# A change to a kernel

A Trainium2 kernel in raw Bass. Each change is traced through the code before it is run; then its result is given, and at the end why.

## The inputs

From the reference program:

~~~python
kernel_name = 'mk_seq_preln_d2_jaxref_r8_522aa0'
~~~

The reference program's inputs, by name, type and shape:

~~~text
L0_attn_encodings: float32 [32, 256, 128]
L0_attn_attn_W: float32 [128, 384]
L0_attn_attn_b: float32 [384]
L0_attn_out_W: float32 [128, 128]
L0_attn_out_b: float32 [128]
L0_ffn_gate: float32 [128, 8]
L0_ffn_W1: float32 [8, 128, 256]
L0_ffn_b1: float32 [8, 256]
L0_ffn_W2: float32 [8, 256, 128]
L0_ffn_b2: float32 [8, 128]
L1_attn_qkv_w: float32 [128, 384]
L1_attn_qkv_b: float32 [384]
L1_attn_out_w: float32 [128, 128]
L1_attn_out_b: float32 [128]
L1_ffn_gate_kernel: float32 [128, 8]
L1_ffn_w0_kernel: float32 [8, 128, 256]
L1_ffn_w1_kernel: float32 [8, 128, 256]
L1_ffn_wo_kernel: float32 [8, 256, 128]
~~~

## The kernel

This version passes the check below. Parts that the changes do not touch are left out, as marked.

~~~python
from contextlib import ExitStack
import concourse.bass as bass
from concourse import mybir
ALU = mybir.AluOpType
ACT = mybir.ActivationFunctionType
AX = mybir.AxisListType
F32 = mybir.dt.float32
F32R = mybir.dt.float32r
BF16 = mybir.dt.bfloat16
P = 128
D = 128
SEQ = 256
TILES = SEQ // P
HEADS = 16
HD = D // HEADS
GROUPS = 4
SLOTS = HEADS // GROUPS
EXPERTS = 8
HID = 256
CHUNKS = HID // P
EPS = 1e-5
SCALE = float(HD) ** -0.5
FILL = -10000.0
FLOOR = -FILL / SCALE
NEG = -1e30
RING = 3
VG, VC = 137, 32
VW = GROUPS * VG
HIDS = 4
ATTN_SLOTS, FFN_SLOTS = 12, 8
AHEAD = 7
UNITS = 3 * GROUPS
class Batch:
    def __init__(self, least, loop, count):
        self.exists = least >= 0 and least < count
        self.past = least >= count
        self.least = min(least, count - 1) if loop is None else least
        self.number = self.least if loop is None else loop * RING + least
        self.ring = self.least % RING
        self.turn = self.least // RING if loop is None else loop + least // RING
# ... lines 41 to 57 left out
    def start(back):
        return Batch(-back, None, count)
    for layer, (attention, prepare, feed_forward) in enumerate(blocks):
        def with_attention(i, slot):
            if i == count + 2 and slot < FFN_SLOTS:
                feed_forward(start, slot)
            if i == count + 3 and slot < FFN_SLOTS:
                prepare(slot)
        def with_feed_forward(i, slot):
            if i == count and slot < AHEAD:
                blocks[layer + 1][0](start, slot)
        pipeline(eng, count, 4, ATTN_SLOTS, attention, AHEAD if layer else 0, with_attention)
        pipeline(eng, count, 2, FFN_SLOTS, feed_forward, FFN_SLOTS, with_feed_forward if layer == 0 else None)
def build(nc, w, x_dram, out_dram):
    BATCHES = x_dram.shape[0]
    with ExitStack() as ctx:
        def sb(name, shape, dt=F32):
            return ctx.enter_context(nc.sbuf_tensor(name, shape, dt))
        def sem(name):
            return ctx.enter_context(nc.semaphore(name))
        X = sb("X", [P, BATCHES * TILES, D])
        kz = sb("kz", [P, RING, HEADS, SEQ], F32R)
        q_stack = sb("q_stack", [P, RING, GROUPS, SEQ], F32R)
# ... lines 81 to 84 left out
        xt_hi = sb("xt_hi", [P, RING, SEQ], F32R)
        xt_lo = sb("xt_lo", [P, RING, SEQ], F32R)
# ... lines 87 to 92 left out
        neg_max = sb("neg_max", [P, RING, 3, HEADS])
        neg_m = sb("neg_m", [P, RING, TILES, HEADS])
        m_pad = sb("m_pad", [P, TILES, P], F32R)
# ... lines 96 to 99 left out
        o_rows = sb("o_rows", [P, 2, SEQ])
        o_sum = sb("o_sum", [P, TILES * SLOTS, GROUPS, HD + 1])
        o_rden = sb("o_rden", [P, TILES * SLOTS * GROUPS])
        o_norm = sb("o_norm", [P, TILES, D])
        o_t = sb("o_t", [P, SEQ])
        ident = sb("ident", [P, P])
        mask = sb("mask", [P, P])
        later = sb("later", [P, 2, P])
        up_part = sb("up_part", [P, EXPERTS, HID], F32R)
# ... lines 109 to 130 left out
        raw_up2 = sb("raw_up2", [P, EXPERTS // 2, HID])
        q_flat = q_stack[:, :, :, :].rearrange("p a b c -> p (a b c)")
        k_flat = halves[:, :, :, :].rearrange("p a b c -> p (a b c)")
        s_flat = up_part[:, :, :].rearrange("p e h -> p (e h)")
        p_flat = probs[:, :, :, :].rearrange("p a b c -> p (a b c)")
        def up_w(k, part, e):
            if k and part:
                flat, at = (q_flat, k_flat)[e // 4], EXPERTS + e % 4
            else:
                flat, at = (k_flat if k else (q_flat, s_flat)[part]), e
            return flat[:, at * HID:(at + 1) * HID]
        def up_raw(k, e):
            return raw_up[:, e, :] if k == 0 else (raw_up2[:, e, :] if e < EXPERTS // 2 else rest2[:, e - EXPERTS // 2, :])
        rest2 = p_flat[:, 0:EXPERTS // 2 * HID].rearrange("p (e h) -> p e h", h=HID)
        hid = p_flat[:, EXPERTS * HID:(EXPERTS + HIDS * CHUNKS) * HID].rearrange("p (a c t) -> p a c t", a=HIDS, c=CHUNKS)
        silu = p_flat[:, (EXPERTS + HIDS * CHUNKS) * HID:(EXPERTS + HIDS * CHUNKS + 2 * CHUNKS) * HID].rearrange("p (a c t) -> p a c t", a=2, c=CHUNKS)
        ps = ctx.enter_context(nc.psum_tensor("ps", [P, 8, 512], F32))
        BS, BT, BO, BA, BB, BR = (0, 1), (2, 3), 4, 5, 6, 7
        U0, U1, BYS, BTR, BG = (2, 3), (4, 7), ((1, 4), (1, 5)), 6, 0
        names = """ln_mv rstd_ok xn_ok t_ps xt_hi_ok xt_lo_ok qk_ps qk_hi_ok qk_lo_ok q_zero
            v_ps v_ok s_ps s_max m_ok mt_ps m_rep st_ps p_exp p_sel pv_ok o_rows_ok ot_ps o_norm_ok
            t2_ps o_t_ok y_ps x_ok u_ps c_ok cu_ok os_ok b_ok st_ok ag_ok nm_ok mh_ok rd_ok""".split()
        S = {n: sem("a_" + n) for n in names + ["r_ok"]}
        fnames = """ln_mv rstd_ok xn_ok t_ps xt_hi_ok xt_lo_ok lg_ps t_ok e_ok g_ok gt_ps gr_ok y9_ps y9_ok
            up_ps silu_ok hid_ok y_ps x_ok st_ok ag_ok top""".split()
        F = {n: sem("f_" + n) for n in fnames}
        stacks_in = [sem(f"stacks_in{r}") for r in range(RING)]
        x_first, x_rest = sem("x_first"), sem("x_rest")
        w_attn = [sem("w_attn0"), sem("w_attn1")]
        w_raw_in = [sem("w_raw_in0"), sem("w_raw_in1")]
        w_gate_in, w_ffn_in, w_split = sem("w_gate_in"), sem("w_ffn_in"), sem("w_split")
        up_in, up2_in, rest2_in, up_hi, up_split = sem("up_in"), sem("up2_in"), sem("rest2_in"), sem("up_hi"), sem("up_split")
        masks_ok, consts_dve, kz_ok = sem("masks_ok"), sem("consts_dve"), sem("kz_ok")
# ... lines 164 to 169 left out
        def after(eng, s, b, per, count, base):
            if b.exists:
                eng.wait_ge(s, b.number * per + (base * per + count))
            elif b.past:
                eng.wait_ge(s, b.number * per + (base * per + per))
        STACK_DMAS = 3 * SLOTS + 3
        def stacks_done(eng, b, layer):
            if b.exists:
                eng.wait_ge(stacks_in[b.ring], (b.turn + (layer * TURNS[b.ring] + 1)) * (16 * STACK_DMAS))
        def tiles(b):
            return X[:, bass.ds(b.number * TILES, TILES), :]
        def one_tile(b, t):
            return X[:, b.number * TILES + t, :]
        def v_view(r, kt, n):
            return v_pad[:, r, kt, :].rearrange("p (g x) -> p g x", g=GROUPS)[:, :, 0:SLOTS * VC]\
                .rearrange("p g (c y) -> p g c y", c=SLOTS)[:, :, :, 0:n]
        TURNS = [(BATCHES - r + RING - 1) // RING for r in range(RING)]
        TOP = 15
        FIRST = 4
# ... lines 189 to 191 left out
        def _(sp):
# ... lines 193 to 205 left out
            def load_up(dst, up, signal):
                sp.dma_start(dst[:, :, :], up.rearrange("e d h -> d e h")).then_inc(signal, 16)
            def load_down(layer):
                sp.dma_start(w_down[:, :, :, :], w["down"][layer].rearrange("e (c p) d -> p e c d", p=P)).then_inc(w_ffn_in, 16)
# ... lines 210 to 213 left out
            def sp_queries(b, part):
                sp.dma_start(q_stack[32 * part:32 * part + 32, b.ring, :, :].bitcast(F32), halves[:, b.ring, 2 * (part == 1), :].bitcast(F32))\
                  .then_inc(stacks_in[b.ring], 16)
            for layer in range(2):
# ... lines 218 to 243 left out
                else:
                    sp.wait_ge(S["pv_ok"], BATCHES * GROUPS * 2)
                    load_up(rest2, w["up"][1][1][EXPERTS // 2:], rest2_in)
            for b in range(0, BATCHES, 4):
# ... lines 248 to 251 left out
        def _(pool):
            done = [0]
            def link(ins):
                done[0] += 1
                ins.then_inc(pool_chain, 1)
                pool.wait_ge(pool_chain, done[0])
# ... lines 258 to 278 left out
            def parts(layer):
                base = layer * BATCHES
                def rstd_of(b, M):
                    after(pool, M["ln_mv"], b, 1, 1, base)
                    ins = nc.gpsimd.tensor_tensor(rstd[:, :], var_eps[:, :], minus_half[:, :], ALU.pow)
                    if M is F:
                        ins.then_inc(F["rstd_ok"], 1)
                    else:
                        ins.then_inc(S["r_ok"], 1)
                        after(pool, S["r_ok"], b, 1, 1, base)
                        pool.sem_inc(pool_passed)
                        for t in range(TILES):
                            ins = nc.gpsimd.tensor_scalar(x_shift[:, t:t + 1], mv[:, t, 0:1], -1.0, rstd[:, t:t + 1], ALU.mult, ALU.mult)
                        ins.then_inc(S["rstd_ok"], 1)
                def select_unit(b, g, kind):
                    after(pool, S["p_exp"], b, UNITS, 3 * g + kind + 1, base)
                    pool.sem_inc(pool_passed)
                    view = probs[:, g, :, (kind - 1) * SEQ:(kind - 1) * SEQ + P]
                    nc.gpsimd.affine_select(out=view, in_=view, compare_op=ALU.is_ge, fill=0.0, base=0,
                                            pattern=[[0, SLOTS], [1, P]], channel_multiplier=-1).then_inc(S["p_sel"], 1)
                def attention(at, slot):
                    b0, b2, b3, b4 = at(0), at(2), at(3), at(4)
                    if slot == 0 and b0.exists:
                        rstd_of(b0, S)
                    if slot == 2 and b0.exists:
                        after(pool, S["xn_ok"], b0, 1, 1, base)
                        if b0.least == 0 and layer == 0:
                            pool.wait_ge(b_out_ok, 2)
                        nc.gpsimd.tensor_tensor(tiles(b0), tiles(b0), b_out[:, layer, :].unsqueeze(1).broadcast_to([P, TILES, D]),
                                                ALU.add).then_inc(S["b_ok"], 1)
                    if slot == 7 and b0.exists:
                        if layer and b0.least == 0:
                            pool.wait_ge(F["y_ps"], BATCHES * EXPERTS)
                        after(pool, S["st_ps"], at(RING), UNITS, UNITS, base)
                        pool.sem_inc(pool_passed)
                        nc.gpsimd.memset(q_stack[:, b0.ring, :, :].bitcast(F32), 0.0).then_inc(S["q_zero"], 1)
                    if slot == 2 and b4.exists and layer == 0:
                        after(pool, S["rd_ok"], b4, 1, 1, base)
                        nc.gpsimd.tensor_tensor(o_norm[:, :, :].rearrange("p t (h r) -> p (t h) r", r=HD), o_sum[:, :, :, :].rearrange("p a g r -> p (a g) r")[:, :, 0:HD],
                                                o_rden[:, :].unsqueeze(2).broadcast_to([P, TILES * HEADS, HD]), ALU.mult).then_inc(S["o_norm_ok"], 1)
                    b, u = (b2, slot - 9) if slot >= 9 else (b3, slot + 3)
                    if b.exists and u % 3:
                        select_unit(b, u // 3, u % 3)
                def feed_forward(at, slot):
                    b0 = at(0)
                    if slot == 0 and b0.exists:
                        rstd_of(b0, F)
                    if slot == 6 and b0.exists:
                        after(pool, F["t_ok"], b0, 1, 1, base)
                        nc.gpsimd.tensor_tensor(gt["e"][:, :, :], base_e[:, :, :], gt["t"][:, :, :], ALU.pow).then_inc(F["e_ok"], 1)
                return attention, lambda slot: None, feed_forward
            run(pool, BATCHES, [parts(0), parts(1)])
        @block.scalar
        def _(act):
            act.wait_ge(consts_dve, 1)
            act.wait_ge(masks_ok, 2)
            for r in range(RING - 1):
                ins = nc.scalar.activation(kz[96:P, r, :, :], one_rows[96:P, :].unsqueeze(2).broadcast_to([32, HEADS, SEQ]), ACT.Copy)
            ins.then_inc(kz_ok, 1)
            def norm_t_hi(b, M, base):
                after(act, M["t_ps"], b, 1, 1, base)
                nc.scalar.activation(xt_hi[:, b.ring, :], ps[:, BB if M is S else BTR, 0:SEQ], ACT.Copy).then_inc(M["xt_hi_ok"], 1)
            def parts(layer):
                base = layer * BATCHES
                def attention(at, slot):
                    b0, b1, b2, b3, b4 = (at(i) for i in range(5))
                    b, u = (b2, slot - 9) if slot >= 9 else (b3, slot + 3)
                    if b.exists:
                        g, kind = u // 3, u % 3
                        after(act, S["st_ps"], b, UNITS, u + 1, base)
                        p = at(3) if slot >= 9 else at(4)
                        if kind == 0:
                            after(act, S["pv_ok"], p, GROUPS, g + 1, base)
                        dst = (probs[:, g, 0:2, 0:SEQ], probs[:, g, 2:4, 0:SEQ], probs[:, g, :, SEQ:3 * P])[kind]
                        nc.scalar.activation(dst, ps[:, BT[u % 2], :].rearrange("p (c q) -> p c q", q=SEQ if kind < 2 else P), ACT.Exp, scale=SCALE)\
                          .then_inc(S["p_exp"], 1)
                    if slot == 1 and b0.exists:
                        after(act, S["rstd_ok"], b0, 1, 1, base)
                        after(act, S["t_ps"], b1, 1, 1, base)
                        for t in range(TILES):
                            ins = nc.scalar.activation(xn[:, t, :], X[:, b0.number * TILES + t, :], ACT.Identity, bias=x_shift[:, t:t + 1], scale=rstd[:, t:t + 1])
                        ins.then_inc(S["xn_ok"], 1)
                    if slot == 0 and b4.exists:
                        after(act, S["pv_ok"], b4, GROUPS, GROUPS, base)
                        after(act, S["ot_ps"], at(5), 1, 1, base)
                        nc.scalar.activation(o_rows[:, :, :].rearrange("p a t -> p (a t)"), ps[:, BO, :], ACT.Copy)\
                          .then_inc(S["o_rows_ok"], 1)
                    if slot == 2 and b1.exists:
                        after(act, S["v_ps"], b1, 1, 1, base)
                        after(act, S["pv_ok"], b4, GROUPS, GROUPS, base)
                        for t in range(TILES):
                            ins = nc.scalar.activation(v_view(b1.ring, t, HD), ps[:, BB, t * P:(t + 1) * P].rearrange("p (g c r) -> p g c r", g=GROUPS, c=SLOTS), ACT.Copy)
                        ins.then_inc(S["v_ok"], 1)
                    if slot == 5 and b4.exists:
                        after(act, S["t2_ps"], b4, 1, 1, base)
                        nc.scalar.activation(o_t[:, :], ps[:, BR, 0:SEQ], ACT.Copy).then_inc(S["o_t_ok"], 1)
                    if slot == 3 and b0.exists:
                        norm_t_hi(b0, S, base)
                    if slot == 5 and b0.exists:
                        if b0.least == 0:
                            act.wait_ge(w_attn[layer], 64)
                        after(act, S["qk_ps"], b0, 1, 1, base)
                        stacks_done(act, at(RING), layer)
                        for t in range(2):
                            ins = nc.scalar.activation(halves[:, b0.ring, t, :], ps[:, BA, t * SEQ:(t + 1) * SEQ], ACT.Identity, bias=b_qk[:, layer, t:t + 1])
                        ins.then_inc(S["qk_hi_ok"], 1)
                    if slot == 7 and b2.exists:
                        after(act, S["mt_ps"], b2, 1, 1, base)
                        after(act, S["s_ps"], b2, UNITS, UNITS, base)
                        nc.scalar.activation(q_stack[96:P, b2.ring, :, :], ps[96:P, BB, 0:SEQ].unsqueeze(1).broadcast_to([32, GROUPS, SEQ]), ACT.Copy)\
                          .then_inc(S["m_rep"], 1)
                        if layer == 0:
                            after(act, S["cu_ok"], at(2 + RING), 1, 1, base)
                            nc.scalar.activation(c_fill[:, b2.ring, :, :], neg_m[:, b2.ring, :, :], ACT.Exp, bias=fill_bias[:, :], scale=SCALE)\
                              .then_inc(S["c_ok"], 1)
                def feed_forward(at, slot):
                    b0, b1, b2 = at(0), at(1), at(2)
                    if slot == 2 and b0.exists:
                        norm_t_hi(b0, F, base)
                    if slot == 3 and b1.exists and layer == 0:
                        after(act, F["gt_ps"], b1, 1, 1, base)
                        after(act, F["y9_ps"], b2, 1, 1, base)
                        nc.scalar.activation(g_rows[:, :], ps[:, BG, 0:SEQ], ACT.Copy).then_inc(F["gr_ok"], 1)
                    if b1.exists:
                        e = slot
# ... lines 404 to 420 left out
                def prepare(e):
                    if e == 0:
                        act.wait_ge(S["pv_ok"], BATCHES * GROUPS * (layer + 1))
                        for r in range(RING):
                            act.wait_ge(stacks_in[r], 16 * STACK_DMAS * TURNS[r] * (layer + 1))
                        act.wait_ge(up_in, 16 * (layer + 1))
                        if layer:
                            act.wait_ge(up2_in, 16)
                    if e == EXPERTS // 2 and layer:
                        act.wait_ge(rest2_in, 16)
                    for k in range(1 + layer):
                        nc.scalar.activation(up_w(k, 0, e), up_raw(k, e), ACT.Copy).then_inc(up_hi, 1)
                return attention, prepare, feed_forward
            run(act, BATCHES, [parts(0), parts(1)])
        @block.tensor
        def _(pe):
            for layer in range(2):
                pe.wait_ge(w_attn[layer], 64)
                pe.wait_ge(b_v_wide, layer + 1)
                pe.wait_ge(consts_dve, 1)
                nc.tensor.matmul(ps[:, BR, layer * D:(layer + 1) * D], o_norm[:, layer, :], w_out[:, layer, :], start=True, stop=True, skip_group_check=True).then_inc(b_v_ps, 1)
            def parts(layer):
                base = layer * BATCHES
                def turn_norm(b, M, bank):
                    after(pe, M["xn_ok"], b, 1, 1, base)
                    if b.least == 0 and M is S and layer == 0:
                        pe.wait_ge(masks_ok, 1)
                    for t in range(TILES):
                        ins = nc.tensor.transpose(ps[:, bank, t * P:(t + 1) * P], xn[:, t, :], ident[:, :])
                    ins.then_inc(M["t_ps"], 1)
                def attention(at, slot):
                    b0, b1, b2, b3, b4 = (at(i) for i in range(5))
                    b, u = (b1, slot - 6) if slot >= 6 else (b2, slot + 6)
                    if b.exists:
                        g, kind = u // 3, u % 3
                        qt, kt = (0, 1, 1)[kind], (0, 0, 1)[kind]
                        if u == 0:
                            if b.least == 0 and layer == 0:
                                pe.wait_ge(kz_ok, 2)
                            stacks_done(pe, b, layer)
                        if u >= 2:
                            after(pe, S["s_max"], b, UNITS, u - 1, base)
                        else:
                            after(pe, S["s_max"], at(2), UNITS, UNITS - 1 + u, base)
                        bank = ps[:, BS[u % 2], :]
                        nc.tensor.matmul(bank, q_stack[:, b.ring, g, qt * P:(qt + 1) * P], kz[:, b.ring, g * SLOTS:(g + 1) * SLOTS, kt * P:(kt + 1) * P],
                                         start=True, stop=True, skip_group_check=True).then_inc(S["s_ps"], 1)
                    if slot == 7 and b2.exists:
                        after(pe, S["m_ok"], b2, 1, 1, base)
                        after(pe, S["xt_lo_ok"], b0, 1, 1, base)
                        for t in range(TILES):
                            ins = nc.tensor.transpose(ps[:, BB, t * P:(t + 1) * P], m_pad[:, t, :].bitcast(F32), ident[:, :])
                        ins.then_inc(S["mt_ps"], 1)
                    b, u = (b2, slot - 9) if slot >= 9 else (b3, slot + 3)
                    if b.exists:
                        g, kind = u // 3, u % 3
                        if u == 0:
                            after(pe, S["m_rep"], b, 1, 1, base)
                        if u >= 2:
                            after(pe, S["p_exp"], b, UNITS, u - 1, base)
                        else:
                            after(pe, S["p_exp"], at(3), UNITS, UNITS - 1 + u, base)
                        heads, kt = (range(2), range(2, 4), range(4))[kind], kind // 2
                        for j, c in enumerate(heads):
                            n = SEQ - kt * P
                            ins = nc.tensor.matmul(ps[:, BT[u % 2], j * n:(j + 1) * n], kz[:, b.ring, g * SLOTS + c, kt * P:(kt + 1) * P],
                                                   q_stack[:, b.ring, g, kt * P:], start=True, stop=True, skip_group_check=True)
                        ins.then_inc(S["st_ps"], 1)
                    if slot in (2, 5, 8, 11) and b3.exists:
                        g = (slot - 2) // 3
                        after(pe, S["p_sel"], b3, 2 * GROUPS, 2 * g + 2, base)
                        if g == 0:
                            after(pe, S["v_ok"], b3, 1, 1, base)
                            after(pe, S["o_rows_ok"], b4, 1, 1, base)
                        col = 0 if g < 3 else SEQ
                        for kt in range(TILES):
                            for c in range(SLOTS):
                                lo = g * P + c * VC if g < 3 else 3 * VG + c * VC
                                ins = nc.tensor.matmul(ps[32 * c:32 * c + 32, BO, col + kt * P:col + SEQ], v_pad[:, b3.ring, kt, lo:lo + 32],
                                                       probs[:, g, c, 0:SEQ] if kt == 0 else probs[:, g, c, SEQ:3 * P],
                                                       start=(kt == 0 and g in (0, 3)), stop=(kt == 1), skip_group_check=True)
                        ins.then_inc(S["pv_ok"], 1)
                    if slot == 2 and b4.exists:
                        after(pe, S["o_rows_ok"], b4, 1, 1, base)
                        after(pe, S["x_ok"], at(5), 1, 1, base)
                        for half in range(2):
                            for t in range(TILES):
                                ins = nc.tensor.transpose(ps[:, BR, (2 * half + t) * P:(2 * half + t + 1) * P], o_rows[:, half, t * P:(t + 1) * P], ident[:, :])
                        ins.then_inc(S["ot_ps"], 1)
                    if slot == 4 and b4.exists:
                        after(pe, S["o_norm_ok"], b4, 1, 1, base)
                        for t in range(TILES):
                            ins = nc.tensor.transpose(ps[:, BR, t * P:(t + 1) * P], o_norm[:, t, :], ident[:, :])
                        ins.then_inc(S["t2_ps"], 1)
                    if slot == 6 and b4.exists:
                        after(pe, S["o_t_ok"], b4, 1, 1, base)
                        for t in range(TILES):
                            ins = nc.tensor.matmul(ps[:, BR, SEQ + t * P:SEQ + (t + 1) * P], o_t[:, t * P:(t + 1) * P], w_out[:, layer, :], start=True, stop=True, skip_group_check=True)
                        ins.then_inc(S["y_ps"], 1)
                    if slot == 1 and b1.exists:
                        after(pe, S["m_rep"], b3, 1, 1, base)
                        after(pe, S["xt_lo_ok"], b1, 1, 1, base)
                        for t in range(TILES):
                            for j, (a, ww) in enumerate(((xt_hi, w_hi), (xt_lo, w_hi), (xt_hi, w_lo))):
                                ins = nc.tensor.matmul(ps[:, BB, t * P:(t + 1) * P], a[:, b1.ring, t * P:(t + 1) * P], ww[:, layer, 2, :], start=(j == 0), stop=(j == 2), skip_group_check=True)
                        ins.then_inc(S["v_ps"], 1)
                    if slot == 3 and b0.exists:
                        after(pe, S["v_ok"], b1, 1, 1, base)
                        turn_norm(b0, S, BB)
                    if slot == 5 and b0.exists:
                        after(pe, S["xt_lo_ok"], b0, 1, 1, base)
                        if b0.least == 0:
                            pe.wait_ge(w_split, 2)
                        after(pe, S["qk_lo_ok"], b1, 1, 1, base)
                        if layer == 0:
                            after(pe, S["cu_ok"], b3, 1, 1, base)
                        for t in range(2):
                            for j, (a, ww) in enumerate(((xt_hi, w_hi), (xt_lo, w_hi), (xt_hi, w_lo))):
                                ins = nc.tensor.matmul(ps[:, BA, t * SEQ:(t + 1) * SEQ], ww[:, layer, t, :], a[:, b0.ring, :], start=(j == 0), stop=(j == 2), skip_group_check=True)
                        ins.then_inc(S["qk_ps"], 1)
                    if slot == 0 and b3.exists and layer == 0:
                        if b3.least == 0:
                            pe.wait_ge(masks_ok, 5)
                        after(pe, S["v_ok"], b3, 1, 1, base)
                        after(pe, S["qk_lo_ok"], b1, 1, 1, base)
                        for t, kt, m, first in ((0, 0, 0, True), (0, 1, 1, False), (1, 1, 0, True)):
                            vv = v_view(b3.ring, kt, HD + 1)
                            ins = nc.tensor.matmul(ps[:, BA, t * 144:(t + 1) * 144], later[:, m, :], vv, start=first, stop=(kt == 1), skip_group_check=True)
                        ins.then_inc(S["u_ps"], 1)
                ups = 1 if layer == 0 else 2
                def feed_forward(at, slot):
                    b0, b1, b2 = at(0), at(1), at(2)
                    if slot == 2 and b1.exists and layer == 0:
                        after(pe, F["g_ok"], b1, 1, 1, base)
                        for t in range(TILES):
                            ins = nc.tensor.transpose(ps[:, BG, t * P:(t + 1) * P], g_pad[:, b1.ring, t, :], ident[:, :])
                        ins.then_inc(F["gt_ps"], 1)
                    if slot == 4 and b1.exists and layer == 0:
                        after(pe, F["gr_ok"], b1, 1, 1, base)
                        after(pe, F["y9_ok"], b2, 1, 1, base)
                        for t in range(TILES):
                            ins = nc.tensor.matmul(ps[:, BG, SEQ + t * P:SEQ + (t + 1) * P], g_rows[:, t * P:(t + 1) * P], b_down[:, :], start=True, stop=True, skip_group_check=True)
                        ins.then_inc(F["y9_ps"], 1)
                    if b1.exists:
                        e = slot
                        if e == 0:
                            after(pe, F["xt_lo_ok"], b1, 1, 1, base)
                        if b1.least == 0:
                            if e == 0:
# ... lines 570 to 577 left out
                        for k in range(ups):
                            bank = (U0, U1)[k][e % 2]
                            for ch in range(CHUNKS):
                                for j, (a, part) in enumerate(((xt_hi, 0), (xt_lo, 0), (xt_hi, 1))):
                                    ins = nc.tensor.matmul(ps[:, bank, ch * SEQ:(ch + 1) * SEQ], up_w(k, part, e)[:, ch * P:(ch + 1) * P], a[:, b1.ring, :], start=(j == 0), stop=(j == 2), skip_group_check=True)
                        ins.then_inc(F["up_ps"], 1)
                    b, e = (b1, slot - 2) if slot >= 2 else (b2, slot + EXPERTS - 2)
                    if b.exists:
# ... lines 586 to 590 left out
                        for t in range(TILES):
                            for ch in range(CHUNKS):
                                ins = nc.tensor.matmul(ps[:, BYS[layer][e % 2], t * P:(t + 1) * P], hid[:, e % HIDS, ch, t * P:(t + 1) * P], w_down[:, e, ch, :], start=(ch == 0), stop=(ch == 1), skip_group_check=True)
                        ins.then_inc(F["y_ps"], 1)
                    if slot == 2 and b0.exists:
# ... lines 596 to 613 left out
        def _(dve):
# ... lines 615 to 624 left out
            for r in range(RING):
                for g in range(GROUPS):
                    at = g * VG + HD
                    ins = nc.vector.memset(v_pad[:, r, :, at:at + 3 * VC + 1:VC], 1.0)
            ins.then_inc(consts_dve, 1)
            chain = [1]
            def link(ins):
                chain[0] += 1
                ins.then_inc(dve_chain, 1)
                dve.wait_ge(dve_chain, chain[0])
            for layer in range(2):
                dve.wait_ge(w_attn[layer], 64)
                nc.vector.tensor_copy(o_norm[:, layer, :], b_v[:, layer:layer + 1].broadcast_to([P, D])).then_inc(b_v_wide, 1)
                dve.wait_ge(w_raw_in[layer], 16)
                link(nc.vector.tensor_copy(w_hi[:, layer, :, :], w_raw[:, layer, :, :]))
                nc.vector.tensor_tensor(w_lo[:, layer, :, :], w_raw[:, layer, :, :], w_hi[:, layer, :, :].bitcast(F32), ALU.subtract).then_inc(w_split, 1)
            dve.wait_ge(b_v_ps, 2)
            for layer in range(2):
                nc.vector.tensor_tensor(b_out[:, layer, :], b_out[:, layer, :], ps[:, BR, layer * D:(layer + 1) * D], ALU.add).then_inc(b_out_ok, 1)
            dve.wait_ge(masks_ok, 2)
            nc.vector.tensor_copy(kz[96:P, RING - 1, :, :], one_rows[96:P, :].unsqueeze(2).broadcast_to([32, HEADS, SEQ])).then_inc(kz_ok, 1)
            def parts(layer):
                base = layer * BATCHES
                def stats_of(b, M, fill=lambda pieces: None):
                    if M is F:
                        after(dve, S["x_ok"], b, 1, 1, base)
                    elif layer:
# ... lines 652 to 656 left out
                    after(dve, M["st_ok"], b, 1, 1, base)
                    dve.sem_inc(dve_passed)
                    for t in range(TILES):
                        ins = nc.vector.bn_aggr(mv[:, t, :], stats[:, t, :])
                    ins.then_inc(M["ag_ok"], 1)
                    fill(2)
                    after(dve, M["ag_ok"], b, 1, 1, base)
                    nc.vector.tensor_scalar(var_eps[:, :], mv[:, :, 1], EPS, None, ALU.add).then_inc(M["ln_mv"], 1)
                def norm_of(b):
                    after(dve, F["rstd_ok"], b, 1, 1, base)
                    for t in range(TILES):
                        ins = nc.vector.tensor_scalar(xn[:, t, :], one_tile(b, t), mv[:, t, 0:1], rstd[:, t:t + 1], ALU.subtract, ALU.mult)
                    ins.then_inc(F["xn_ok"], 1)
                def norm_t_lo(b, M):
                    after(dve, M["xt_hi_ok"], b, 1, 1, base)
                    nc.vector.tensor_tensor(xt_lo[:, b.ring, :], ps[:, BB if M is S else BTR, 0:SEQ], xt_hi[:, b.ring, :].bitcast(F32), ALU.subtract).then_inc(M["xt_lo_ok"], 1)
                def attention(at, slot):
                    b0, b1, b2, b3, b4 = (at(i) for i in range(5))
                    b, u = (b1, slot - 6) if slot >= 6 else (b2, slot + 6)
                    g, kind = u // 3, u % 3
                    sent = [0]
                    def maximum(pieces):
                        for c in range(sent[0], pieces if b.exists else 0):
                            if c == 0:
                                if u == 0 and b.least == 0 and layer == 0:
                                    dve.wait_ge(masks_ok, 5)
                                after(dve, S["s_ps"], b, UNITS, u + 1, base)
                            if kind != 1:
                                if c == 0:
                                    dve.sem_inc(dve_passed)
                                ins = nc.vector.tensor_tensor_reduce(out=ps[:, BS[u % 2], c * P:(c + 1) * P], in0=ps[:, BS[u % 2], c * P:(c + 1) * P], in1=mask[:, :], scale=-1.0, scalar=3e38,
                                                                     op0=ALU.add, op1=ALU.min, accum_out=neg_max[:, b.ring, kind, g * SLOTS + c:g * SLOTS + c + 1])
                            elif c == 0:
                                ins = nc.vector.tensor_reduce(neg_max[:, b.ring, kind, g * SLOTS:(g + 1) * SLOTS], ps[:, BS[u % 2], :].rearrange("p (c k) -> p c k", c=SLOTS),
                                                              AX.X, ALU.max, negate=True)
                            if c == (0 if kind == 1 else SLOTS - 1):
                                ins.then_inc(S["s_max"], 1)
                        sent[0] = max(sent[0], pieces)
                    if slot == 0 and b0.exists:
                        if layer == 0 and b0.least == 0:
                            dve.wait_ge(x_first, 16)
                        if layer == 0 and b0.least == FIRST:
                            dve.wait_ge(x_rest, 16)
                        stats_of(b0, S, maximum)
                    if slot == 1 and b3.exists and layer == 0:
                        after(dve, S["u_ps"], b3, 1, 1, base)
                        after(dve, S["c_ok"], b3, 1, 1, base)
                        for t in range(TILES):
                            out = c_u[:, b3.ring, t * SLOTS:(t + 1) * SLOTS, :, :]
                            ins = nc.vector.tensor_tensor(out, ps[:, BA, t * 144:(t + 1) * 144].rearrange("p (g c r) -> p c g r", g=GROUPS, c=SLOTS),
                                                          c_fill[:, b3.ring, t, :].rearrange("p (g c) -> p c g", g=GROUPS).unsqueeze(3).broadcast_to([P, SLOTS, GROUPS, HD + 1]), ALU.mult)
                        ins.then_inc(S["cu_ok"], 1)
                    if slot == 6 and b2.exists:
                        nm, m = neg_max[:, b2.ring, :, :], neg_m[:, b2.ring, :, :]
                        after(dve, S["s_max"], b2, UNITS, UNITS, base)
                        if layer == 0:
                            after(dve, S["c_ok"], at(2 + RING), 1, 1, base)
# ... lines 714 to 720 left out
                        after(dve, S["mt_ps"], at(3), 1, 1, base)
                        nc.vector.tensor_copy(m_pad[:, :, 96:P:2], m).then_inc(S["mh_ok"], 1)
                        maximum(2)
                        after(dve, S["mh_ok"], b2, 1, 1, base)
                        nc.vector.tensor_tensor(m_pad[:, :, 97:P:2], m, m_pad[:, :, 96:P:2].bitcast(F32), ALU.subtract).then_inc(S["m_ok"], 1)
                    if slot == 7 and b0.exists:
                        after(dve, S["qk_hi_ok"], b0, 1, 1, base)
                        for t in range(2):
                            ins = nc.vector.scalar_tensor_tensor(out=halves[:, b0.ring, 2 + t, :], in0=ps[:, BA, t * SEQ:(t + 1) * SEQ], scalar=b_qk[:, layer, t:t + 1],
                                                                 in1=halves[:, b0.ring, t, :].bitcast(F32), op0=ALU.add, op1=ALU.subtract)
                        ins.then_inc(S["qk_lo_ok"], 1)
                    maximum(SLOTS)
                    if slot == 2 and b4.exists:
                        after(dve, S["ot_ps"], b4, 1, 1, base)
                        sums = [(gg, ps[:, BR, part * SEQ:(part + 1) * SEQ].rearrange("p (a b) -> p a b", b=32)[:, :, 0:(HD + 1) * n].rearrange("p a (g r) -> p a g r", g=n))
                                for part, gg, n in ((0, slice(0, 3), 3), (1, slice(3, 4), 1))]
                        rden = o_rden[:, :].rearrange("p (a g) -> p a g", g=GROUPS)
                        if layer == 0:
# ... lines 739 to 741 left out
                            after(dve, S["os_ok"], b4, 1, 1, base)
                            nc.vector.reciprocal(rden, o_sum[:, :, :, HD]).then_inc(S["rd_ok"], 1)
                        else:
                            for gg, src in sums:
# ... lines 746 to 754 left out
                    if slot == 8 and b4.exists:
                        after(dve, S["y_ps"], b4, 1, 1, base)
                        after(dve, S["b_ok"], b4, 1, 1, base)
                        nc.vector.tensor_tensor(tiles(b4), tiles(b4), ps[:, BR, SEQ:2 * SEQ].rearrange("p (t d) -> p t d", t=TILES), ALU.add).then_inc(S["x_ok"], 1)
                def prepare(e):
                    for k in range(1 + layer):
                        dve.wait_ge(up_hi, EXPERTS * layer + e * (1 + layer) + k + 1)
                        nc.vector.tensor_tensor(up_w(k, 1, e), up_raw(k, e), up_w(k, 0, e).bitcast(F32), ALU.subtract).then_inc(up_split, 1)
                def feed_forward(at, slot):
                    b0, b1, b2 = at(0), at(1), at(2)
# ... lines 765 to 785 left out
                    if slot == 0 and b0.exists:
                        if b0.least == 0 and layer == 0:
                            dve.wait_ge(w_gate_in, 64)
                            link(nc.vector.tensor_copy(gate_hi[:, :, :], gate_raw[:, :, :]))
                            nc.vector.tensor_tensor(gate_lo[:, :, :], gate_raw[:, :, :], gate_hi[:, :, :].bitcast(F32), ALU.subtract).then_inc(w_split, 1)
                        stats_of(b0, F)
                    if slot == 1 and b0.exists:
# ... lines 793 to 798 left out
                def top_two(b, part):
                    count = [(0, 5, 11)[part]]
                    def chained(ins):
                        count[0] += 1
                        ins.then_inc(F["top"], 1)
                        after(dve, F["top"], b, TOP, count[0], base)
                    def wide(s):
                        return s[:, :].unsqueeze(2).broadcast_to([P, TILES, EXPERTS])
                    def first_of(hot, key, mk, se):
                        chained(nc.vector.tensor_tensor(gt[key][:, :, :], gt[hot][:, :, :], rank[:, :, :], ALU.mult))
                        chained(nc.vector.tensor_reduce(gs[mk][:, :], gt[key][:, :, :], AX.X, ALU.max))
                        chained(nc.vector.tensor_tensor(gt[se][:, :, :], gt[key][:, :, :], wide(gs[mk]), ALU.is_equal))
                    if part == 0:
                        logits = ps[:, BG, 0:TILES * EXPERTS].rearrange("p (t e) -> p t e", t=TILES)
                        after(dve, F["lg_ps"], b, 1, 1, base)
                        chained(nc.vector.tensor_reduce(gs["v1"][:, :], logits, AX.X, ALU.max))
                        nc.vector.tensor_tensor(gt["t"][:, :, :], logits, wide(gs["v1"]), ALU.subtract).then_inc(F["t_ok"], 1)
                        after(dve, F["t_ok"], b, 1, 1, base)
                        chained(nc.vector.tensor_scalar(gt["hot"][:, :, :], gt["t"][:, :, :], 0.0, None, ALU.is_ge))
# ... lines 818 to 824 left out
                        chained(nc.vector.tensor_tensor(gt["both"][:, :, :], gt["sel1"][:, :, :], gt["sel2"][:, :, :], ALU.add))
# ... lines 826 to 833 left out
def kernel(**inputs):
# ... lines 835 to 839 left out
    def dram(name, a):
        a = _np.ascontiguousarray(a)
        arrays[name] = a
        return nc.dram_tensor(name, a.shape, mybir.dt.from_np(a.dtype), kind="ExternalInput").ap()
    i = {k: _np.asarray(v) for k, v in inputs.items()}
    w0, w1 = i["L0_attn_attn_W"], i["L1_attn_qkv_w"]
    b0, b1 = i["L0_attn_attn_b"], i["L1_attn_qkv_b"]
    def columns(a):
        return _np.concatenate([a[:, 0:2].transpose(0, 1, 2, 4, 3).reshape(len(a), 2, D), a[:, 2:3].transpose(0, 1, 3, 2, 4).reshape(len(a), 1, D)], 1)
# ... lines 849 to 863 left out
    out = nc.dram_tensor("out", x.shape, F32, kind="ExternalOutput").ap()
# ... lines 865 to 868 left out
~~~

## The check

Each version is built for the chip and then run in the instruction-level simulator with its race detector on. The run must end, and the outputs must be finite and agree with the reference within bounds. A version can fail by a data race, a semaphore race, a deadlock, NaN or inf, wrong values, a read of memory that it has not written, or a refusal by the build. The simulator fills memory that was never written with NaN and refuses most reads of bytes that still belong to an earlier tile. The race detector takes semaphore waits and drains, with what follows from them, as order. Queue order serves between TensorE's matmuls and transposes, except in the row-tile case below; on another engine it does not order a compute instruction's write after an earlier compute instruction's read, whatever the distance. It also counts as data races, when nothing orders them, two engines on one PSUM bank and 32-partition quadrant, reads included; two matmuls from different row tiles of one tiling mode into one bank and quadrant; and two Pool instructions in which different Q7 cores both read or both write the same 16 partitions, the cores being counted from each operand's start partition. A wait on an engine's compute instruction covers its earlier compute instructions. Most reads of SBUF or PSUM bytes last written under another tensor's name are refused, padding included.

## Change 1, to the kernel above

~~~diff
--- before.py
+++ after.py
@@ -145,7 +145,7 @@
         hid = p_flat[:, EXPERTS * HID:(EXPERTS + HIDS * CHUNKS) * HID].rearrange("p (a c t) -> p a c t", a=HIDS, c=CHUNKS)
         silu = p_flat[:, (EXPERTS + HIDS * CHUNKS) * HID:(EXPERTS + HIDS * CHUNKS + 2 * CHUNKS) * HID].rearrange("p (a c t) -> p a c t", a=2, c=CHUNKS)
         ps = ctx.enter_context(nc.psum_tensor("ps", [P, 8, 512], F32))
-        BS, BT, BO, BA, BB, BR = (0, 1), (2, 3), 4, 5, 6, 7
+        BS, BT, BO, BA, BR = (0, 1, 6), (2, 3), 4, 5, 7
         U0, U1, BYS, BTR, BG = (2, 3), (4, 7), ((1, 4), (1, 5)), 6, 0
         names = """ln_mv rstd_ok xn_ok t_ps xt_hi_ok xt_lo_ok qk_ps qk_hi_ok qk_lo_ok q_zero
             v_ps v_ok s_ps s_max m_ok mt_ps m_rep st_ps p_exp p_sel pv_ok o_rows_ok ot_ps o_norm_ok
@@ -337,7 +337,7 @@
             ins.then_inc(kz_ok, 1)
             def norm_t_hi(b, M, base):
                 after(act, M["t_ps"], b, 1, 1, base)
-                nc.scalar.activation(xt_hi[:, b.ring, :], ps[:, BB if M is S else BTR, 0:SEQ], ACT.Copy).then_inc(M["xt_hi_ok"], 1)
+                nc.scalar.activation(xt_hi[:, b.ring, :], ps[:, BA if M is S else BTR, 0:SEQ], ACT.Copy).then_inc(M["xt_hi_ok"], 1)
             def parts(layer):
                 base = layer * BATCHES
                 def attention(at, slot):
@@ -367,7 +367,7 @@
                         after(act, S["v_ps"], b1, 1, 1, base)
                         after(act, S["pv_ok"], b4, GROUPS, GROUPS, base)
                         for t in range(TILES):
-                            ins = nc.scalar.activation(v_view(b1.ring, t, HD), ps[:, BB, t * P:(t + 1) * P].rearrange("p (g c r) -> p g c r", g=GROUPS, c=SLOTS), ACT.Copy)
+                            ins = nc.scalar.activation(v_view(b1.ring, t, HD), ps[:, BA, t * P:(t + 1) * P].rearrange("p (g c r) -> p g c r", g=GROUPS, c=SLOTS), ACT.Copy)
                         ins.then_inc(S["v_ok"], 1)
                     if slot == 5 and b4.exists:
                         after(act, S["t2_ps"], b4, 1, 1, base)
@@ -385,7 +385,7 @@
                     if slot == 7 and b2.exists:
                         after(act, S["mt_ps"], b2, 1, 1, base)
                         after(act, S["s_ps"], b2, UNITS, UNITS, base)
-                        nc.scalar.activation(q_stack[96:P, b2.ring, :, :], ps[96:P, BB, 0:SEQ].unsqueeze(1).broadcast_to([32, GROUPS, SEQ]), ACT.Copy)\
+                        nc.scalar.activation(q_stack[96:P, b2.ring, :, :], ps[96:P, BA, 0:SEQ].unsqueeze(1).broadcast_to([32, GROUPS, SEQ]), ACT.Copy)\
                           .then_inc(S["m_rep"], 1)
                         if layer == 0:
                             after(act, S["cu_ok"], at(2 + RING), 1, 1, base)
@@ -458,18 +458,19 @@
                             if b.least == 0 and layer == 0:
                                 pe.wait_ge(kz_ok, 2)
                             stacks_done(pe, b, layer)
-                        if u >= 2:
-                            after(pe, S["s_max"], b, UNITS, u - 1, base)
+                        if u >= 3:
+                            after(pe, S["s_max"], b, UNITS, u - 2, base)
                         else:
-                            after(pe, S["s_max"], at(2), UNITS, UNITS - 1 + u, base)
-                        bank = ps[:, BS[u % 2], :]
+                            after(pe, S["s_max"], at(2), UNITS, UNITS - 2 + u, base)
+                        bank = ps[:, BS[u % 3], :]
                         nc.tensor.matmul(bank, q_stack[:, b.ring, g, qt * P:(qt + 1) * P], kz[:, b.ring, g * SLOTS:(g + 1) * SLOTS, kt * P:(kt + 1) * P],
                                          start=True, stop=True, skip_group_check=True).then_inc(S["s_ps"], 1)
                     if slot == 7 and b2.exists:
                         after(pe, S["m_ok"], b2, 1, 1, base)
+                        after(pe, S["qk_lo_ok"], b0, 1, 1, base)
                         after(pe, S["xt_lo_ok"], b0, 1, 1, base)
                         for t in range(TILES):
-                            ins = nc.tensor.transpose(ps[:, BB, t * P:(t + 1) * P], m_pad[:, t, :].bitcast(F32), ident[:, :])
+                            ins = nc.tensor.transpose(ps[:, BA, t * P:(t + 1) * P], m_pad[:, t, :].bitcast(F32), ident[:, :])
                         ins.then_inc(S["mt_ps"], 1)
                     b, u = (b2, slot - 9) if slot >= 9 else (b3, slot + 3)
                     if b.exists:
@@ -519,14 +520,16 @@
                         ins.then_inc(S["y_ps"], 1)
                     if slot == 1 and b1.exists:
                         after(pe, S["m_rep"], b3, 1, 1, base)
+                        if layer == 0:
+                            after(pe, S["cu_ok"], b3, 1, 1, base)
                         after(pe, S["xt_lo_ok"], b1, 1, 1, base)
                         for t in range(TILES):
                             for j, (a, ww) in enumerate(((xt_hi, w_hi), (xt_lo, w_hi), (xt_hi, w_lo))):
-                                ins = nc.tensor.matmul(ps[:, BB, t * P:(t + 1) * P], a[:, b1.ring, t * P:(t + 1) * P], ww[:, layer, 2, :], start=(j == 0), stop=(j == 2), skip_group_check=True)
+                                ins = nc.tensor.matmul(ps[:, BA, t * P:(t + 1) * P], a[:, b1.ring, t * P:(t + 1) * P], ww[:, layer, 2, :], start=(j == 0), stop=(j == 2), skip_group_check=True)
                         ins.then_inc(S["v_ps"], 1)
                     if slot == 3 and b0.exists:
                         after(pe, S["v_ok"], b1, 1, 1, base)
-                        turn_norm(b0, S, BB)
+                        turn_norm(b0, S, BA)
                     if slot == 5 and b0.exists:
                         after(pe, S["xt_lo_ok"], b0, 1, 1, base)
                         if b0.least == 0:
@@ -543,6 +546,7 @@
                             pe.wait_ge(masks_ok, 5)
                         after(pe, S["v_ok"], b3, 1, 1, base)
                         after(pe, S["qk_lo_ok"], b1, 1, 1, base)
+                        after(pe, S["m_rep"], b3, 1, 1, base)
                         for t, kt, m, first in ((0, 0, 0, True), (0, 1, 1, False), (1, 1, 0, True)):
                             vv = v_view(b3.ring, kt, HD + 1)
                             ins = nc.tensor.matmul(ps[:, BA, t * 144:(t + 1) * 144], later[:, m, :], vv, start=first, stop=(kt == 1), skip_group_check=True)
@@ -669,7 +673,7 @@
                     ins.then_inc(F["xn_ok"], 1)
                 def norm_t_lo(b, M):
                     after(dve, M["xt_hi_ok"], b, 1, 1, base)
-                    nc.vector.tensor_tensor(xt_lo[:, b.ring, :], ps[:, BB if M is S else BTR, 0:SEQ], xt_hi[:, b.ring, :].bitcast(F32), ALU.subtract).then_inc(M["xt_lo_ok"], 1)
+                    nc.vector.tensor_tensor(xt_lo[:, b.ring, :], ps[:, BA if M is S else BTR, 0:SEQ], xt_hi[:, b.ring, :].bitcast(F32), ALU.subtract).then_inc(M["xt_lo_ok"], 1)
                 def attention(at, slot):
                     b0, b1, b2, b3, b4 = (at(i) for i in range(5))
                     b, u = (b1, slot - 6) if slot >= 6 else (b2, slot + 6)
@@ -684,10 +688,10 @@
                             if kind != 1:
                                 if c == 0:
                                     dve.sem_inc(dve_passed)
-                                ins = nc.vector.tensor_tensor_reduce(out=ps[:, BS[u % 2], c * P:(c + 1) * P], in0=ps[:, BS[u % 2], c * P:(c + 1) * P], in1=mask[:, :], scale=-1.0, scalar=3e38,
+                                ins = nc.vector.tensor_tensor_reduce(out=ps[:, BS[u % 3], c * P:(c + 1) * P], in0=ps[:, BS[u % 3], c * P:(c + 1) * P], in1=mask[:, :], scale=-1.0, scalar=3e38,
                                                                      op0=ALU.add, op1=ALU.min, accum_out=neg_max[:, b.ring, kind, g * SLOTS + c:g * SLOTS + c + 1])
                             elif c == 0:
-                                ins = nc.vector.tensor_reduce(neg_max[:, b.ring, kind, g * SLOTS:(g + 1) * SLOTS], ps[:, BS[u % 2], :].rearrange("p (c k) -> p c k", c=SLOTS),
+                                ins = nc.vector.tensor_reduce(neg_max[:, b.ring, kind, g * SLOTS:(g + 1) * SLOTS], ps[:, BS[u % 3], :].rearrange("p (c k) -> p c k", c=SLOTS),
                                                               AX.X, ALU.max, negate=True)
                             if c == (0 if kind == 1 else SLOTS - 1):
                                 ins.then_inc(S["s_max"], 1)
~~~

### Trace

1. The hunks, in order.
- Bank tuple: `BB` (6) goes away and `BS` becomes (0, 1, 6). `BA` stays 5.
- ScalarE `norm_t_hi`, the V copy and the `m_rep` copy now read bank 5 instead of bank 6.
- PE S units: bank `BS[u % 3]`. The waits become `u - 2` for u >= 3, else `UNITS - 2 + u` on `at(2)`.
- PE slot 7: the m transposes go to bank 5, with an added `qk_lo_ok` wait on b0.
- PE slot 1: the V matmul goes to bank 5, with an added `cu_ok` wait on b3 in layer 0.
- PE slot 3: `turn_norm` goes to bank 5.
- PE slot 0: the u matmul gains an `m_rep` wait on b3.
- DVE `norm_t_lo` reads bank 5. `maximum` uses `u % 3`.

2. Leftover names. `BB` appears in `norm_t_hi`, the V copy, `m_rep`, the m transposes, V, `turn_norm` and `norm_t_lo`, and each of these is edited. No printed line still uses it. The operand kinds are unchanged, since only the bank number moves, so engine legality is unaffected.

3. S ring of three banks. Unit u uses bank u % 3, so its previous occupant is unit u-3. For u = 3 the wait is `s_max` 1, which means unit 0 is done. For u = 11 it is 9, which means unit 8 is done. For u = 0, 1, 2 the wait on the previous batch is 10, 11, 12, so units 9, 10, 11 are done, on banks 0, 1, 6. UNITS is 12 and 12 % 3 = 0, so the rotation restarts evenly at every batch. DVE uses the same `u % 3`. The ring closes.

4. Bank 6 against the feed-forward's `BTR = 6`. Do S units overlap with FFN transposes? FFN work starts at i = count + 2. The last S unit, u = 11, is issued at i = count + 1, slot 5. At slot 7 of that trip PE waits `m_ok`, and DVE reaches that only after `after(dve, S["s_max"], b2, UNITS, UNITS, base)`. So bank 6 is free before the FFN transposes. In the other direction, layer 1's u = 2 is issued at slot 8, past the AHEAD slots. PE has already waited `F["xt_lo_ok"]` for each FFN batch, and that instruction follows the ScalarE read. Closed.

5. Bank 5 in a middle trip, PE order: slot 0 u(b3), slot 1 V(b1), slot 3 transposes(b0), slot 5 qk(b0), slot 7 m transposes(b2).
- Slot 0 follows last trip's m transposes. `m_rep` on b3 covers that read, since b3 was b2 then.
- Slot 1 follows u: `cu_ok` on b3 covers the DVE read. In layer 1 it follows the m transposes: `m_rep` on b3 covers them.
- Slot 3 follows V: `v_ok` on b1.
- Slot 5 follows the transposes: `xt_lo_ok` on b0, and DVE issued that after `xt_hi_ok`.
- Slot 7 follows qk: the new `qk_lo_ok` on b0.
The steady state is ordered.

6. Does the new slot 7 wait deadlock? PE waits for DVE's `qk_lo_ok` of b0. DVE issues it at slot 7 ahead of `maximum(SLOTS)` for that slot. It needs `qk_hi_ok` from ScalarE slot 5, which needs `qk_ps` from PE slot 5. DVE's slot 6 `maximum` needs PE's slot 6 S matmul. All of these lie before the wait in PE order. No cycle shows. The slot 1 wait on `cu_ok` needs `u_ps` from slot 0 and `c_ok` from ScalarE's previous trip, so it also closes.

7. Bank 5 in the drain. At i = count, b0 is past, so slots 3 and 5 issue nothing and the m transposes at slot 7 follow V directly. Is ScalarE's V copy (slot 2) done? `qk_lo_ok` and `xt_lo_ok` on a past batch are old values. However, PE's slot 5 transposed-score unit u = 8 waits `p_exp` up to unit 6, which ScalarE issued at slot 3, after the V copy. A wait on that covers the earlier copy. Closed.

8. Bank 5 in the fill. Trip i = 0: b0 is batch 0, and b1 to b4 have negative `least`, so neither `exists` nor `past` holds and `after` emits nothing for them.
- PE slot 3 writes transposes of batch 0 into bank 5. Slot 5 waits `xt_lo_ok` and writes qk into `ps[:, BA, 0:512]`, incrementing `qk_ps`.
- Slot 7's block is skipped because b2 does not exist, so the new `qk_lo_ok` wait is not emitted. S units at slots 6 to 11 are for b1, which does not exist.

Trip i = 1: b1 is batch 0, b3 is -2.
- Slot 0: the u block needs `b3.exists` and is skipped, with its `qk_lo_ok` on b1. The S and score units are for b2 and b3, also absent.
- Slot 1: `after(pe, S["m_rep"], b3, ...)` emits nothing and `after(pe, S["cu_ok"], b3, ...)` emits nothing. `after(pe, S["xt_lo_ok"], b1, 1, 1, base)` was already satisfied before qk. PE then writes V into `ps[:, BA, 0:256]`.

9. Is anything else ordering that write against the qk readers? ScalarE's qk copy waits `qk_ps` and reads `ps[:, BA, t * SEQ:(t + 1) * SEQ]`. DVE's `scalar_tensor_tensor` reads the same columns after `qk_hi_ok`. PE's first wait on `qk_lo_ok` for batch 0 is slot 5 of trip 1, after V. No printed PE wait between qk at (0, 5) and V at (1, 1) depends on either reader. Before the change V went to bank 6, whose reader `xt_lo_ok` covers, so bank 5 was not involved. TensorE issue order places V after the qk matmuls, but it says nothing about ScalarE and DVE. The Trainium skill's PSUM page says two engines on one bank and quadrant at once collide, and that the hardware does not arbitrate.

10. Trip i = 2, for comparison: b3 is -1, still absent. But PE's slot 0 unit, u = 6 of batch 0, waits `s_max` 4. DVE reached those units after its slot 7 `qk_lo_ok` of batch 1, so V of batch 1 is covered. The hole is therefore in trip 1 alone, and it recurs at the start of layer 1, where batch 0 begins with the same absent b2 and b3. The body of `pipeline` is left out. The printed `start` uses `Batch(-back, None, count)`, which matches this fill.

11. Weighing. The S ring, the FFN overlap, the steady state and the drain close. The fill does not: V of batch 0 is issued right behind qk of batch 0 into the same bank, with no wait on ScalarE or DVE in between. The lack of order is structural, so the detector should see it on any schedule. Overwritten q and k values would come later as wrong numbers. The forecast is a data race on PSUM bank 5 between PE's V matmul and the ScalarE and DVE reads of qk.

Verdict before the run: it fails with a data race (chance of passing: 5 in 100).

### Result

The version failed with a data race.

~~~text
PsumBankConflict: PSUM bank conflict (core 0): Activation READ(ps) and the earlier PE WRITE(ps) both use PSUM bank 5, partitions 0-31, and nothing orders them: the earlier instruction is PE instruction #16 and engine Activation is only synchronized with PE instructions through #10.
Prior Instruction I-3081 :  PE Matmult out=[dt.float32@ps_set+2688:[[4096, 128], [1, 128]]] in=[dt.float32r@w_lo_set+256:[[768, 128], [1, 128]], dt.float32r@xt_hi_set+128:[[768, 128], [1, 128]]] start_tensor_calc=False stop_tensor_calc=True tile_size=(128, 128) tile_position=(0, 0)  update:S[a_v_ps]++1
Current Instruction I-1356 : ACT Activation wait:S[a_qk_ps]>=1 out=[dt.float32r@halves_set:[[3072, 128], [1, 256]]] in=[dt.float32@ps_set+2560:[[4096, 128], [1, 256]], dt.float32@b_qk_set:[[4, 128], [1, 1]], 1, 0] func=ActivationFunctionType.Identity 
~~~

## Trying a fix

Step 9 found this: PE #16 is V's last product (offset 2688, bank 5, `a_v_ps`), while ScalarE's qk copy at 2560 is synchronized only through #10. The slot 1 V block must wait for `qk_lo_ok` on b1, which also covers `qk_hi_ok`.

~~~diff
--- before.py
+++ after.py
@@ -524,4 +524,5 @@
                             after(pe, S["cu_ok"], b3, 1, 1, base)
                         after(pe, S["xt_lo_ok"], b1, 1, 1, base)
+                        after(pe, S["qk_lo_ok"], b1, 1, 1, base)
                         for t in range(TILES):
                             for j, (a, ww) in enumerate(((xt_hi, w_hi), (xt_lo, w_hi), (xt_hi, w_lo))):
~~~

DVE raises `qk_lo_ok` after its own read of bank 5 and after `qk_hi_ok`, so one wait orders both readers before V, in both layers. The increment comes from the previous trip and needs only earlier PE work, so no cycle appears. Transposes, m transposes and u keep their waits in the fill and the drain. The remaining risk is an order, perhaps in left-out lines, that rested on the older, tighter `s_max` waits. Chance of passing: 88 in 100.

The patched version passed the check.

The pass confirms that the ordered pair no longer conflicts and that no other fault shows under the check; the patched version was not run on a chip. The patch cures the fault: V now waits for both qk readers of its batch. It gives up the overlap of V with those readers in the fill; from trip 2 on, other waits already imply that order. The worry over the looser `s_max` waits did not come true here.

## Why change 1 failed

The rule that decides, in the message and the Trainium skill's PSUM page, is that two engines on one bank and quadrant must be ordered. By that page the chip does not arbitrate and colliding reads return wrong data. V also overwrites columns 0 to 255 of qk, where q lies, so a chip could be harmed too (not run). In the first kernel V went to bank 6, whose readers in the fill `xt_lo_ok` covered.

The trace in hindsight. Steps 8 and 9 decided it: the empty `after` calls in the fill and the missing wait between qk and V. Step 10 is loose on one point: DVE runs unit 0 of batch 0 at slot 6 of trip 1, before its `qk_lo_ok` of batch 1. Its conclusion holds, because `s_max` 4 needs unit 3, which DVE reaches at slot 9. Step 11 is wrong that k values are overwritten: V writes columns 0 to 255 only, and k lies in columns 256 to 511. Recounted: `s_max` waits 10, 11, 12 for units 0 to 2, and `p_exp` 7 for score unit 8. The result confirms the ScalarE half of the pair; the DVE half rests on the code, since the message names only Activation.

Step 10's remark that the hole recurs in layer 1 rests on `pipeline`, whose body is left out, and no run tested it alone; the patched line stands outside the `layer == 0` test, so it covers both layers. Step 4 also leans on partly unprinted feed-forward code. The patched version's pass settles, for the checker, the doubts on the S ring, the drain and deadlock.

To carry over. When a change moves several uses onto one PSUM bank in a software pipeline, walk the fill trips with every wait on an absent batch struck out, and check that each new writer still waits, directly or through other waits, for the readers of the bank's previous contents.
